# Rebalancing the last tile's pair-product evacuation and low-row DMA moves among the sync, scalar, vector and GpSimd engines

A Trainium2 kernel in raw Bass, reviewed for correctness before it was run.

## The reference

~~~python
import numpy as np
import jax
import jax.numpy as jnp
def _softmax(x, axis=-1):
    return jax.nn.softmax(x, axis=axis)
def _gelu(x):
    return jax.nn.gelu(x, approximate=True)
def _silu(x):
    return jax.nn.silu(x)
def _sigmoid(x):
    return jax.nn.sigmoid(x)
def _layernorm(x, axis=-1, eps=1e-05):
    m = jnp.mean(x, axis=axis, keepdims=True)
    v = jnp.var(x, axis=axis, keepdims=True)
    return (x - m) / jnp.sqrt(v + eps)
def _scatter_add(tgt, idx, src, axis=0):
    return tgt.at[idx].add(src)
def _segment_sum(src, seg, n):
    return jax.ops.segment_sum(src, seg, n)
kernel_name = 'mk_dlrm_tower_d1_rec_r8_766735'
def setup_inputs(seed: int=0):
    np.random.seed(seed)
    _w = jnp.asarray
    def _rec_inputs():
        import jax
        import jax.numpy as jnp
        _tk = jax.random.key(seed)
        ids = jnp.stack([jax.random.randint(jax.random.fold_in(_tk, 200 + f), (512,), 0, v, jnp.int32) for f, v in enumerate([12500, 125000, 1250, 12500, 1000, 1000, 1000, 12500, 12500, 1250, 12500, 1250, 1000, 1250, 1250, 1250, 1000, 12500, 1250, 12500, 12500, 1250, 1250, 1000, 1250, 1250])], axis=1)
        tbl_0 = 0.05 * jax.random.normal(jax.random.fold_in(_tk, 500 + 0), (12500, 128), jnp.float32)
        tbl_1 = 0.05 * jax.random.normal(jax.random.fold_in(_tk, 500 + 1), (125000, 128), jnp.float32)
        tbl_2 = 0.05 * jax.random.normal(jax.random.fold_in(_tk, 500 + 2), (1250, 128), jnp.float32)
        tbl_3 = 0.05 * jax.random.normal(jax.random.fold_in(_tk, 500 + 3), (12500, 128), jnp.float32)
        tbl_4 = 0.05 * jax.random.normal(jax.random.fold_in(_tk, 500 + 4), (1000, 128), jnp.float32)
        tbl_5 = 0.05 * jax.random.normal(jax.random.fold_in(_tk, 500 + 5), (1000, 128), jnp.float32)
        tbl_6 = 0.05 * jax.random.normal(jax.random.fold_in(_tk, 500 + 6), (1000, 128), jnp.float32)
        tbl_7 = 0.05 * jax.random.normal(jax.random.fold_in(_tk, 500 + 7), (12500, 128), jnp.float32)
        tbl_8 = 0.05 * jax.random.normal(jax.random.fold_in(_tk, 500 + 8), (12500, 128), jnp.float32)
        tbl_9 = 0.05 * jax.random.normal(jax.random.fold_in(_tk, 500 + 9), (1250, 128), jnp.float32)
        tbl_10 = 0.05 * jax.random.normal(jax.random.fold_in(_tk, 500 + 10), (12500, 128), jnp.float32)
        tbl_11 = 0.05 * jax.random.normal(jax.random.fold_in(_tk, 500 + 11), (1250, 128), jnp.float32)
        tbl_12 = 0.05 * jax.random.normal(jax.random.fold_in(_tk, 500 + 12), (1000, 128), jnp.float32)
        tbl_13 = 0.05 * jax.random.normal(jax.random.fold_in(_tk, 500 + 13), (1250, 128), jnp.float32)
        tbl_14 = 0.05 * jax.random.normal(jax.random.fold_in(_tk, 500 + 14), (1250, 128), jnp.float32)
        tbl_15 = 0.05 * jax.random.normal(jax.random.fold_in(_tk, 500 + 15), (1250, 128), jnp.float32)
        tbl_16 = 0.05 * jax.random.normal(jax.random.fold_in(_tk, 500 + 16), (1000, 128), jnp.float32)
        tbl_17 = 0.05 * jax.random.normal(jax.random.fold_in(_tk, 500 + 17), (12500, 128), jnp.float32)
        tbl_18 = 0.05 * jax.random.normal(jax.random.fold_in(_tk, 500 + 18), (1250, 128), jnp.float32)
        tbl_19 = 0.05 * jax.random.normal(jax.random.fold_in(_tk, 500 + 19), (12500, 128), jnp.float32)
        tbl_20 = 0.05 * jax.random.normal(jax.random.fold_in(_tk, 500 + 20), (12500, 128), jnp.float32)
        tbl_21 = 0.05 * jax.random.normal(jax.random.fold_in(_tk, 500 + 21), (1250, 128), jnp.float32)
        tbl_22 = 0.05 * jax.random.normal(jax.random.fold_in(_tk, 500 + 22), (1250, 128), jnp.float32)
        tbl_23 = 0.05 * jax.random.normal(jax.random.fold_in(_tk, 500 + 23), (1000, 128), jnp.float32)
        tbl_24 = 0.05 * jax.random.normal(jax.random.fold_in(_tk, 500 + 24), (1250, 128), jnp.float32)
        tbl_25 = 0.05 * jax.random.normal(jax.random.fold_in(_tk, 500 + 25), (1250, 128), jnp.float32)
        _rk = jax.random.fold_in(_tk, 7)
        r_dense = -0.000520686 + 1.00062 * jax.random.normal(jax.random.fold_in(_rk, 101), (512, 128), jnp.float32)
        W_top1 = 0.0456912 * jax.random.normal(jax.random.fold_in(_tk, 801), (479, 512), jnp.float32)
        W_top2 = 0.0441942 * jax.random.normal(jax.random.fold_in(_tk, 802), (512, 256), jnp.float32)
        W_top3 = 0.0625 * jax.random.normal(jax.random.fold_in(_tk, 803), (256, 1), jnp.float32)
        b_top1 = jnp.zeros((512,), jnp.float32)
        b_top2 = jnp.zeros((256,), jnp.float32)
        return (r_dense, ids, tbl_0, tbl_1, tbl_2, tbl_3, tbl_4, tbl_5, tbl_6, tbl_7, tbl_8, tbl_9, tbl_10, tbl_11, tbl_12, tbl_13, tbl_14, tbl_15, tbl_16, tbl_17, tbl_18, tbl_19, tbl_20, tbl_21, tbl_22, tbl_23, tbl_24, tbl_25, W_top1, b_top1, W_top2, b_top2, W_top3)
    r_dense, ids, tbl_0, tbl_1, tbl_2, tbl_3, tbl_4, tbl_5, tbl_6, tbl_7, tbl_8, tbl_9, tbl_10, tbl_11, tbl_12, tbl_13, tbl_14, tbl_15, tbl_16, tbl_17, tbl_18, tbl_19, tbl_20, tbl_21, tbl_22, tbl_23, tbl_24, tbl_25, W_top1, b_top1, W_top2, b_top2, W_top3 = _rec_inputs()
    def _L0_rec_setup():
        import jax, jax.numpy as jnp
        import numpy as np
        B, NUM_EMBS, D = (2048, 26, 128)
        key = jax.random.key(seed)
        k1, k2 = jax.random.split(key)
        dense = jax.random.normal(k1, (B, D), dtype=jnp.float32)
        embs = jax.random.normal(k2, (B, NUM_EMBS, D), dtype=jnp.float32)
        return {'dense': dense, 'embs': embs}
    _L0_rec_all = _L0_rec_setup()
    _L0_rec_in = {k: v for k, v in _L0_rec_all.items() if k in ()}
    del _L0_rec_all
    return {'r_dense': r_dense, 'ids': ids, 'tbl_0': tbl_0, 'tbl_1': tbl_1, 'tbl_2': tbl_2, 'tbl_3': tbl_3, 'tbl_4': tbl_4, 'tbl_5': tbl_5, 'tbl_6': tbl_6, 'tbl_7': tbl_7, 'tbl_8': tbl_8, 'tbl_9': tbl_9, 'tbl_10': tbl_10, 'tbl_11': tbl_11, 'tbl_12': tbl_12, 'tbl_13': tbl_13, 'tbl_14': tbl_14, 'tbl_15': tbl_15, 'tbl_16': tbl_16, 'tbl_17': tbl_17, 'tbl_18': tbl_18, 'tbl_19': tbl_19, 'tbl_20': tbl_20, 'tbl_21': tbl_21, 'tbl_22': tbl_22, 'tbl_23': tbl_23, 'tbl_24': tbl_24, 'tbl_25': tbl_25, 'W_top1': W_top1, 'b_top1': b_top1, 'W_top2': W_top2, 'b_top2': b_top2, 'W_top3': W_top3}
def reference(r_dense, ids, tbl_0, tbl_1, tbl_2, tbl_3, tbl_4, tbl_5, tbl_6, tbl_7, tbl_8, tbl_9, tbl_10, tbl_11, tbl_12, tbl_13, tbl_14, tbl_15, tbl_16, tbl_17, tbl_18, tbl_19, tbl_20, tbl_21, tbl_22, tbl_23, tbl_24, tbl_25, W_top1, b_top1, W_top2, b_top2, W_top3):
    import jax
    import jax.numpy as jnp
    def _L0_rec_ref(dense, embs):
        import jax, jax.numpy as jnp
        import numpy as np
        B, NUM_EMBS, D = (2048, 26, 128)
        T = jnp.concatenate([dense[:, None, :], embs], axis=1)
        N = T.shape[1]
        Z = jnp.einsum('bnd,bmd->bnm', T, T)
        iu0, iu1 = jnp.triu_indices(N, k=1)
        return Z[:, iu0, iu1]
    e = jnp.stack([tbl_0[ids[:, 0]], tbl_1[ids[:, 1]], tbl_2[ids[:, 2]], tbl_3[ids[:, 3]], tbl_4[ids[:, 4]], tbl_5[ids[:, 5]], tbl_6[ids[:, 6]], tbl_7[ids[:, 7]], tbl_8[ids[:, 8]], tbl_9[ids[:, 9]], tbl_10[ids[:, 10]], tbl_11[ids[:, 11]], tbl_12[ids[:, 12]], tbl_13[ids[:, 13]], tbl_14[ids[:, 14]], tbl_15[ids[:, 15]], tbl_16[ids[:, 16]], tbl_17[ids[:, 17]], tbl_18[ids[:, 18]], tbl_19[ids[:, 19]], tbl_20[ids[:, 20]], tbl_21[ids[:, 21]], tbl_22[ids[:, 22]], tbl_23[ids[:, 23]], tbl_24[ids[:, 24]], tbl_25[ids[:, 25]]], axis=1)
    z = _L0_rec_ref(r_dense, e)
    z = z.reshape(z.shape[0], -1)
    h = jnp.concatenate([z, r_dense], axis=1)
    h = jnp.maximum(h @ W_top1 + b_top1, 0.0)
    h = jnp.maximum(h @ W_top2 + b_top2, 0.0)
    y = h @ W_top3
    return y
_drawn_inputs = setup_inputs
def setup_inputs(seed=0):
    import zlib
    import numpy as np
    out = dict(_drawn_inputs(seed))
    spreads = {'b_top1': (0.0, 0.1), 'b_top2': (0.0, 0.1)}
    factors = {}
    for name, (base, spread) in spreads.items():
        noise = np.random.default_rng([zlib.crc32(name.encode()), seed]).standard_normal(out[name].shape)
        drawn = base * np.exp(spread * noise) if base else spread * noise
        out[name] = jnp.asarray(drawn.astype(out[name].dtype))
    for name, factor in factors.items():
        out[name] = (out[name] * factor).astype(out[name].dtype)
    return out
~~~

## The kernel before

This version passed the check below.

~~~python
from contextlib import ExitStack
import concourse.bass as bass
from concourse import mybir
P = 128
BATCH = 512
TILES = BATCH // P
D = 128
SIZES = [12500, 125000, 1250, 12500, 1000, 1000, 1000, 12500, 12500, 1250, 12500, 1250, 1000, 1250, 1250, 1250, 1000,
         12500, 1250, 12500, 12500, 1250, 1250, 1000, 1250, 1250]
FIELDS = len(SIZES)
PLACES = FIELDS + 1
PAD = 32
SAMPLES = 4
H1 = 512
H2 = 256
ONEHOT = [4, 5, 6, 12, 16, 23, 2, 9, 11, 13, 14, 15]
K_OH = len(ONEHOT)
OH_ROWS = P
OH_CHUNKS = [-(-SIZES[f] // OH_ROWS) for f in ONEHOT]
KINDS = sorted(set(OH_CHUNKS))
MOST = max(OH_CHUNKS)
TABLES = 5
VECTOR_ROWS = [(2, 2), (2, 3), (3, 0), (3, 2)]
IDS = 5
HEADED = 2
HEAD = 3
PARTS = 3
HOTS = 8
GROUP = 4
CHUNKS_PER_ROW = 3
CHUNKS_BEHIND = 14
GATHER_AFTER = {37: ("gram", 1), 38: ("burst", 2), 40: ("gram", 2), 41: ("burst", 3), 42: ("gram", 3),
                43: ("burst", 4), 44: ("gram", 4), 48: ("burst", 5), 50: ("gram", 5), 52: ("burst", 6), 53: ("gram", 6)}
ACT_EVERY = 5
RELU_INSIDE = (2, 1)
DENSE_AFTER = 5
COPIED_AFTER = 8
ROWS_AFTER = {4: [(0, 0)], 5: [(0, 1)], 6: [(0, 2)], 7: [(0, 3)], 8: [(1, 0)], 9: [(1, 1)]}
GATHERED = [f for f in range(FIELDS) if f not in ONEHOT]
PLACE_FIELDS = ONEHOT + GATHERED
FIRST = 1 + K_OH
ROW_TILES = TILES
LOOKUP_BANKS = 6
GROUPS = [(a, min(4, PLACES - a)) for a in range(FIRST, PLACES, 4)]
CHUNKS = 3
QUADS = P // PAD
LOW = FIELDS - QUADS * CHUNKS
SMALL = LOW - QUADS * CHUNKS
HIGH_ROWS = [LOW + CHUNKS * (g + 1) for g in range(QUADS)]
LOW_ROWS = [LOW - CHUNKS * g for g in range(QUADS)]
LOW_AT = [PAD - n for n in LOW_ROWS]
SMALL_AT = [PAD * (QUADS - SMALL + n) + HIGH_ROWS[QUADS - SMALL + n] for n in range(SMALL)]
MOVES = QUADS + SMALL
SCALAR_MOVES = 2
SHARED_MOVES = 3
PIECES = H2 // P
BLOCKS = H1 // P
BIAS_AT = PAD + HIGH_ROWS[1]
HALVES = 2
COUPLE = 2
COUPLED = PAD + FIELDS
GRAM_BANKS = 4
BANK = 512
QH = P // SAMPLES // HALVES
ACT_SAMPLES = 2
WARM_UP = 19
LOW_PARTS = {(i, OH_CHUNKS[i] // 2 + 1): (i + 1, 0, OH_CHUNKS[i + 1]) for i in range(1, K_OH - 1)}
LOW_PARTS.update({(0, 0): (0, 0, HEAD), (0, 4): (0, HEAD, OH_CHUNKS[0]), (0, 5): (1, 0, HEAD),
                  (1, 1): (1, HEAD, OH_CHUNKS[1])})
def timeline():
    steps = []
    for i in range(K_OH):
        steps.append(("onehot", 0, i))
        steps += [("rows", t, g) for t, g in ROWS_AFTER.get(i, [])]
    steps += [("rows", 1, 2), ("burst", 0, 0), ("rows", 1, 3), ("gram", 0, 0), ("rows", 2, 0), ("burst", 0, 1),
              ("dense", 0, 0), ("gram", 0, 1), ("burst", 1, 0), ("rows", 2, 1), ("gram", 1, 0), ("burst", 1, 1),
              ("gram", 1, 1), ("layer1", 0, 0), ("rows", 2, 2), ("layer1", 0, 1), ("rows", 2, 3), ("layer2", 0, 0),
              ("burst", 2, 0), ("gram", 2, 0), ("dense", 1, 0), ("burst", 2, 1), ("layer1", 1, 0), ("gram", 2, 1),
              ("layer1", 1, 1), ("rows", 3, 0), ("rows", 3, 1), ("dense", 2, 0), ("layer2", 1, 0), ("layer1", 2, 0),
              ("rows", 3, 2), ("layer1", 2, 1), ("rows", 3, 3), ("burst", 3, 0), ("gram", 3, 0), ("burst", 3, 1),
              ("gram", 3, 1), ("layer2", 2, 0), ("dense", 3, 0), ("layer1", 3, 0), ("layer2", 3, 0), ("turn", 0, 0),
              ("layer3", 3, 0)]
    return steps
STEPS = timeline()
def banks_filled(step):
    return sum(kind == "rows" for kind, _, _ in STEPS[:STEPS.index(step) + 1])
def rows_copied(n, vector):
    made = [(t, g) for kind, t, g in STEPS if kind == "rows"][:n]
    return sum((step in VECTOR_ROWS) == vector for step in made)
def first_hot(i):
    return sum(OH_CHUNKS[:i])
def ends_group(k):
    return k % GROUP == GROUP - 1 or k + 1 in [first_hot(i + 1) for i in range(K_OH)]
def groups_used(n):
    return sum(ends_group(k) for k in range(n - 1)) + 1
def chunks_first(j):
    return min(j * CHUNKS_PER_ROW - CHUNKS_BEHIND, first_hot(K_OH))
def split_parts(i, c):
    return i + min(i, HEADED) + (1 if i >= HEADED or c < HEAD else 2)
def by_both(t, u):
    return t == TILES - 1 and u % 2 == 1
def units_ready(t, u):
    if by_both(t, u):
        return u // 2 + 1
    return t + 1 + (u // 2 if t == TILES - 1 else 0)
def by_scalar(k):
    return k % ACT_EVERY == ACT_EVERY - 1
def hots_made(k, scalar):
    return sum(by_scalar(x) == scalar for x in range(k + 1))
def dlrm_tower(nc, dense, ids, ids_oh, tbls, small, w1, w2, tail, ends, out):
    f32, f32r, i32 = mybir.dt.float32, mybir.dt.float32r, mybir.dt.int32
    ALU, ACT = mybir.AluOpType, mybir.ActivationFunctionType
    with ExitStack() as ctx:
        def sb(name, shape, dt=f32):
            return ctx.enter_context(nc.sbuf_tensor(name, shape, dt))
        def pb(name, shape):
            return ctx.enter_context(nc.psum_tensor(name, shape, f32))
        def sem(name):
            return ctx.enter_context(nc.semaphore(name))
        idx = sb("idx", [P, TILES, len(GATHERED)], i32)
        dense_t = sb("dense_t", [D, BATCH])
        rows = sb("rows", [P, ROW_TILES, len(GATHERED), D])
        XT = sb("XT", [P, BATCH, PAD])
        Zt = sb("Zt", [P, TILES, CHUNKS, P])
        w1_sb = sb("w1_sb", [P, CHUNKS + 1, H1])
        w2_sb = sb("w2_sb", [P, BLOCKS, H2])
        tail_sb = sb("tail_sb", [P, 2, PIECES])
        ident = sb("ident", [P, P])
        h2 = sb("h2", [P, PIECES, P])
        ends_sb = sb("ends_sb", [P, 2, H2])
        h2_sum_sb = sb("h2_sum_sb", [P, H2])
        y_column = sb("y_column", [P, TILES - 1])
        y = sb("y", [1, P])
        y_rows = sb("y_rows", [TILES - 1, P])
        ids_bc = sb("ids_bc", [OH_ROWS, IDS, BATCH], i32)
        rownum_i = sb("rownum_i", [OH_ROWS, len(KINDS), MOST], i32)
        rownum = sb("rownum", [OH_ROWS, len(KINDS), MOST])
        minus_row = sb("minus_row", [OH_ROWS, len(KINDS), MOST])
        table = sb("table", [OH_ROWS, TABLES, MOST * D])
        t_hi = sb("t_hi", [OH_ROWS, PARTS, MOST * D], f32r)
        t_lo = sb("t_lo", [OH_ROWS, PARTS, MOST * D], f32r)
        hot = sb("hot", [OH_ROWS, HOTS, BATCH], f32r)
        apart = sb("apart", [OH_ROWS, 2, BATCH])
        Zlow = table.rearrange("p t w -> p (t w)")[0:LOW, 0:2 * LOW * P].rearrange("p (t n b) -> p t n b", t=2, n=LOW)
        h1 = apart.rearrange("p t (u b) -> p t u b", b=P)
        tp = pb("tp", [P, 2, BATCH])
        work = pb("work", [P, LOOKUP_BANKS, BANK])
        gr = work[:, 0:GRAM_BANKS, :].rearrange("p (h k) (q n) -> p h (k q) n", h=HALVES, n=COUPLE * PAD)
        l2 = work[:, GRAM_BANKS, :]
        l1 = work[:, GRAM_BANKS + 1, :].rearrange("p (u b) -> p u b", b=P)
        idx_in, dense_in, w1_in, w2_in = sem("idx_in"), sem("dense_in"), sem("w1_in"), sem("w2_in")
        ids_in = [sem(f"ids_in{i}") for i in range(K_OH)]
        tail_in = [sem(f"tail_in{i}") for i in range(HEADED)]
        table_in = [sem(f"table_in{i}") for i in range(K_OH)]
        rows_in = [[sem(f"rows_in{t}_{g}") for g in range(len(GROUPS))] for t in range(TILES)]
        low_in = [sem(f"low_in{t}") for t in range(TILES)]
        tail_in_last, ends_in = sem("tail_in_last"), sem("ends_in")
        low_in_pool, y_out = sem("low_in_pool"), sem("y_out")
        ident_zero, ident_ready, xt_ready, zt_ready = (
            sem("ident_zero"), sem("ident_ready"), sem("xt_ready"), sem("zt_ready"))
        iota_ready, rownum_ready = sem("iota_ready"), sem("rownum_ready")
        hi_ready, lo_ready, apart_ready = sem("hi_ready"), sem("lo_ready"), sem("apart_ready")
        hot_dve, hot_act, hot_used = sem("hot_dve"), sem("hot_act"), sem("hot_used")
        lookup_copied, last_copied, dense_copied = sem("lookup_copied"), sem("last_copied"), sem("dense_copied")
        tp_full, tp_act, tp_dve = sem("tp_full"), sem("tp_act"), sem("tp_dve")
        gram_full, gram_dve, gram_act = sem("gram_full"), sem("gram_dve"), sem("gram_act")
        burst_done = sem("burst_done")
        low_dve, low_act = sem("low_dve"), sem("low_act")
        l1_part, l1_full, h1_ready, l2_full = sem("l1_part"), sem("l1_full"), sem("h1_ready"), sem("l2_full")
        h1_act, h2_act = sem("h1_act"), sem("h2_act")
        h2_sum, h2_ready, l3_full, y_ready = sem("h2_sum"), sem("h2_ready"), sem("l3_full"), sem("y_ready")
        turn_full, rows_ready, last_ready = sem("turn_full"), sem("rows_ready"), sem("last_ready")
        def lookup_bank(i):
            return work[:, i % LOOKUP_BANKS, :]
        def l1_block(t, u):
            if t < TILES - 1:
                return l1[:, u, :]
            if u < COUPLE:
                return tp[:, u, 0:P]
            return work[:, u - COUPLE, 0:P]
        def l2_block(t, v):
            if t < TILES - 1:
                return l2[:, 0:H2] if t < TILES - 2 else work[:, GRAM_BANKS + 1, 0:H2]
            return work[:, GRAM_BANKS - 1 - v, 0:P]
        l3 = tp[0:1, 0, P:2 * P]
        y_turned = tp[0:TILES - 1, 1, P:2 * P]
        block = ctx.enter_context(nc.Block())
        def low_stars(queue, t, quadrants, moved):
            queue.wait_ge(low_dve, HALVES * (t + 1))
            queue.wait_ge(low_act, HALVES * (t + 1))
            queue.wait_ge(zt_ready, 1)
            for g in quadrants:
                n = LOW_ROWS[g]
                queue.dma_start(Zt[PAD * g + LOW_AT[g]:PAD * (g + 1), t, :, :].rearrange("n c b -> n (c b)"),
                                Zlow[0:n, t % 2, n - CHUNKS:n, :].rearrange("n c b -> n (c b)")).then_inc(moved, 16)
        @block.sync
        def _(sp):
            def table_ids(i):
                if i >= IDS:
                    sp.wait_ge(hot_used, groups_used(first_hot(i - IDS + 1)))
                sp.dma_start(ids_bc[:, i % IDS, :],
                             ids_oh[i, :, :]).then_inc(ids_in[i], 16)
            sp.dma_start(idx[:], ids.rearrange("p (t f) -> p t f", t=TILES)).then_inc(idx_in, 16)
            table_ids(0)
            for i in range(K_OH):
                n = OH_CHUNKS[i]
                if i >= TABLES:
                    sp.wait_ge(lo_ready, split_parts(i - TABLES, MOST))
                for part, (c0, c1) in enumerate([(0, HEAD), (HEAD, n)] if i < HEADED else [(0, n)]):
                    if i == 0 and part == 0:
                        continue
                    sp.dma_start(table[:, i % TABLES, c0 * D:c1 * D],
                                 small[i][:, c0 * D:c1 * D]).then_inc(table_in[i] if part == 0 else tail_in[i], 16)
                if i > 0:
                    table_ids(i)
                if i == DENSE_AFTER:
                    sp.dma_start(dense_t[:], dense).then_inc(dense_in, 16)
            sp.dma_start(w1_sb[:], w1).then_inc(w1_in, 16)
            sp.dma_start(w2_sb[:], w2.rearrange("(j p) k -> p j k", p=P)).then_inc(w2_in, 16)
            sp.dma_start(tail_sb[:], tail).then_inc(tail_in_last, 16)
            sp.dma_start(ends_sb[:], ends.broadcast_to((P, 2 * H2)).rearrange("p (e k) -> p e k", e=2)).then_inc(ends_in, 16)
            for t in range(TILES):
                low_stars(sp, t, range(QUADS - (SHARED_MOVES if t == TILES - 1 else SCALAR_MOVES)), low_in[t])
                for n, at in enumerate(SMALL_AT):
                    sp.dma_start(Zt[at:at + 1, t, n:SMALL, :],
                                 Zlow[n:n + 1, t % 2, n:SMALL, :]).then_inc(low_in[t], 16)
            sp.wait_ge(rows_ready, 1)
            sp.dma_start(out[0:(TILES - 1) * P, :].rearrange("(t p) o -> t (p o)", t=TILES - 1), y_rows[:]).then_inc(y_out, 16)
            sp.wait_ge(last_ready, 1)
            sp.dma_start(out[(TILES - 1) * P:BATCH, :].rearrange("p o -> o p"), y[:]).then_inc(y_out, 16)
            sp.wait_ge(y_out, 16 * 2)
        @block.gpsimd
        def _(pool):
            nc.gpsimd.memset(ident[:], 0.0).then_inc(ident_zero, 1)
            for v, n in enumerate(KINDS):
                nc.gpsimd.iota(rownum_i[:, v, :], pattern=[[1, MOST]], base=0,
                               channel_multiplier=n).then_inc(iota_ready, 1)
            pool.wait_ge(ident_zero, 1)
            nc.gpsimd.affine_select(out=ident[:], in_=ident[:], compare_op=ALU.not_equal, fill=1.0, base=0,
                                    pattern=[[-1, P]], channel_multiplier=1).then_inc(ident_ready, 1)
            nc.gpsimd.memset(Zt[:], 1.0).then_inc(zt_ready, 1)
            def row_turn(j):
                if 0 < chunks_first(j) and chunks_first(j - 1) < first_hot(K_OH):
                    pool.wait_ge(hot_used, groups_used(chunks_first(j)))
                if j in GATHER_AFTER:
                    kind, n = GATHER_AFTER[j]
                    if kind == "burst":
                        pool.wait_ge(burst_done, n)
                    else:
                        pool.wait_ge(gram_full, n)
            pool.wait_ge(idx_in, 16)
            for t in range(TILES):
                for g, (a, n) in enumerate(GROUPS):
                    for place in range(a, a + n):
                        f = PLACE_FIELDS[place - 1]
                        row_turn(t * len(GATHERED) + place - FIRST)
                        nc.gpsimd.indirect_dma_start(
                            rows[:, t, place - FIRST, :], None, tbls[f],
                            bass.IndirectOffsetOnAxis(ap=idx[:, t, place - FIRST:place - FIRST + 1], axis=0)).then_inc(rows_in[t][g], 16)
            low_stars(nc.gpsimd, TILES - 1, range(QUADS - SHARED_MOVES, QUADS), low_in_pool)
        @block.tensor
        def _(pe):
            banks, halves = 0, 0
            def from_dense(t, u):
                nc.tensor.matmul(l1_block(t, u), w1_sb[:, CHUNKS, u * P:(u + 1) * P], dense_t[:, t * P:(t + 1) * P],
                                 start=t == TILES - 1 or u == 0, stop=False)
            def from_pairs(t, u):
                for c in range(CHUNKS):
                    last = nc.tensor.matmul(l1_block(t, u), w1_sb[:, c, u * P:(u + 1) * P],
                                            Zt[:, t, c, :], start=False,
                                            stop=c == CHUNKS - 1 and (t == TILES - 1 or u == BLOCKS - 1))
                return last
            def couples(t, i, half, first, end):
                for q in range(first, end):
                    for s in range(0, SAMPLES, COUPLE):
                        b = t * P + (i * SAMPLES + s) * QH + COUPLE * q
                        last = nc.tensor.matmul(gr[PAD * s:PAD * s + COUPLED, half, q, 0:COUPLE * FIELDS],
                                                XT[:, b:b + COUPLE, :].rearrange("d s n -> d (s n)")[:, 0:COUPLED],
                                                XT[:, b:b + COUPLE, 1:PLACES], start=True, stop=True)
                return last
            def rows_moved(n):
                if rows_copied(n, False):
                    pe.wait_ge(tp_act, rows_copied(n, False))
                if rows_copied(n, True):
                    pe.wait_ge(tp_dve, rows_copied(n, True))
            pe.wait_ge(ident_ready, 1)
            for _ in range(WARM_UP):
                nc.tensor.transpose(l1[:, 0, :], ident[:], ident[:])
            for kind, t, i in STEPS:
                tile = slice(t * P, (t + 1) * P)
                bank = banks % 2
                if kind == "rows":
                    if banks >= 2:
                        rows_moved(banks - 1)
                    banks += 1
                if kind == "rows":
                    a, n = GROUPS[i]
                    pe.wait_ge(rows_in[t][i], 16 * n)
                    for j in range(n):
                        last = nc.tensor.transpose(tp[:, bank, j * P:(j + 1) * P],
                                                   rows[:, t, a + j - FIRST, :], ident[:])
                    last.then_inc(tp_full, 1)
                elif kind == "onehot":
                    n = OH_CHUNKS[i]
                    if i >= LOOKUP_BANKS:
                        pe.wait_ge(lookup_copied, i - LOOKUP_BANKS + 1)
                    bank = lookup_bank(i)
                    for c in range(n):
                        k = first_hot(i) + c
                        if c == 0 or (i < HEADED and c == HEAD):
                            pe.wait_ge(hi_ready, split_parts(i, c))
                            pe.wait_ge(lo_ready, split_parts(i, c))
                        pe.wait_ge(hot_act if by_scalar(k) else hot_dve, hots_made(k, by_scalar(k)))
                        nc.tensor.matmul(bank, t_hi[:, i % PARTS, c * D:(c + 1) * D], hot[:, k % HOTS, :],
                                         start=c == 0, stop=False)
                        last = nc.tensor.matmul(bank, t_lo[:, i % PARTS, c * D:(c + 1) * D],
                                                hot[:, k % HOTS, :], start=False, stop=c == n - 1)
                        if ends_group(k):
                            last.then_inc(hot_used, 1)
                elif kind == "burst":
                    rows_moved(banks_filled(("rows", t, len(GROUPS) - 1)))
                    if halves == 0:
                        pe.wait_ge(lookup_copied, K_OH - 1)
                        pe.wait_ge(last_copied, 1)
                        pe.wait_ge(dense_copied, 1)
                        pe.wait_ge(xt_ready, 1)
                    if halves >= HALVES:
                        pe.wait_ge(gram_dve, halves - HALVES + 1)
                        pe.wait_ge(gram_act, halves - HALVES + 1)
                    couples(t, i, halves % HALVES, 0, QH // 2).then_inc(burst_done, 1)
                elif kind == "gram":
                    couples(t, i, halves % HALVES, QH // 2, QH).then_inc(gram_full, 1)
                    halves += 1
                elif kind == "dense":
                    if t == 0:
                        pe.wait_ge(lookup_copied, K_OH)
                        pe.wait_ge(w1_in, 16)
                        pe.wait_ge(dense_in, 16)
                    elif t < TILES - 1:
                        pe.wait_ge(h1_ready, t)
                    else:
                        pe.wait_ge(gram_dve, HALVES * TILES - 1)
                        pe.wait_ge(gram_act, HALVES * TILES - 1)
                        rows_moved(banks)
                    for u in range(BLOCKS):
                        from_dense(t, u)
                elif kind == "layer1" and t == TILES - 1:
                    pe.wait_ge(gram_dve, HALVES * TILES)
                    pe.wait_ge(gram_act, HALVES * TILES)
                    pe.wait_ge(low_in[t], 16 * (MOVES - SHARED_MOVES))
                    pe.wait_ge(low_in_pool, 16 * SHARED_MOVES)
                    for u in range(BLOCKS):
                        from_pairs(t, u).then_inc(l1_full, 1)
                elif kind == "layer1":
                    if i == 0:
                        pe.wait_ge(gram_dve, HALVES * (t + 1))
                        pe.wait_ge(gram_act, HALVES * (t + 1))
                        pe.wait_ge(low_in[t], 16 * MOVES)
                    for u in range(i * BLOCKS // 2, (i + 1) * BLOCKS // 2):
                        last = from_pairs(t, u)
                    last.then_inc(l1_part, 1)
                elif kind == "layer2" and t < TILES - 1:
                    if t == 0:
                        pe.wait_ge(w2_in, 16)
                    elif t == 1:
                        pe.wait_ge(y_ready, 1)
                    pe.wait_ge(h1_ready, t + 1)
                    for u in range(BLOCKS):
                        last = nc.tensor.matmul(l2_block(t, 0), h1[:, t % 2, u, :], w2_sb[:, u, :], start=u == 0,
                                                stop=u == BLOCKS - 1)
                    last.then_inc(l2_full, 1)
                elif kind == "layer2":
                    for v in range(PIECES):
                        for u in range(BLOCKS):
                            if by_both(t, u):
                                pe.wait_ge(h1_act, units_ready(t, u))
                            else:
                                pe.wait_ge(h1_ready, units_ready(t, u))
                            last = nc.tensor.matmul(l2_block(t, v), w2_sb[:, u, v * P:(v + 1) * P],
                                                    h1[:, t % 2, u, :], start=u == 0, stop=u == BLOCKS - 1)
                        last.then_inc(l2_full, 1)
                elif kind == "layer3":
                    for v in range(PIECES):
                        if v == 0:
                            pe.wait_ge(h2_ready, 1)
                        else:
                            pe.wait_ge(h2_act, 1)
                        last = nc.tensor.matmul(l3, tail_sb[:, 1, v:v + 1], h2[:, v, :], start=v == 0,
                                                stop=v == PIECES - 1)
                    last.then_inc(l3_full, 1)
                elif kind == "turn":
                    pe.wait_ge(y_ready, TILES - 1)
                    nc.tensor.transpose(y_turned, y_column[:], ident[:]).then_inc(turn_full, 1)
        def column(s):
            return s % COUPLE * FIELDS
        def copy_low(copy, t, h, half, s):
            first = h * SAMPLES * QH + s // COUPLE * COUPLE * QH + s % COUPLE
            end = first + COUPLE * QH - 1
            return copy(Zlow[:, t % 2, :, first:end:COUPLE],
                        gr[PAD * s:PAD * s + LOW, half, :, column(s):column(s) + LOW].rearrange("n q m -> n m q"))
        def copy_high(copy, t, h, half, s):
            first = h * SAMPLES * QH + s // COUPLE * COUPLE * QH + s % COUPLE
            end = first + COUPLE * QH - 1
            for g, n in enumerate(HIGH_ROWS):
                last = copy(Zt[PAD * g:PAD * g + n, t, :, first:end:COUPLE],
                            gr[PAD * s:PAD * s + n, half, :, column(s) + n - CHUNKS:column(s) + n].rearrange("n q c -> n c q"))
            return last
        def copy_rows(copy, t, g):
            a, n = GROUPS[g]
            bank = (banks_filled(("rows", t, g)) - 1) % 2
            return copy(XT[:, t * P:(t + 1) * P, a:a + n],
                        tp[:, bank, 0:n * P].rearrange("p (n b) -> p b n", n=n))
        @block.scalar
        def _(act):
            halves = 0
            def high_part(i, c0, c1):
                act.wait_ge(tail_in[i] if i < HEADED and c0 else table_in[i], 16)
                if i >= PARTS:
                    act.wait_ge(hot_used, groups_used(first_hot(i - PARTS + 1)))
                nc.scalar.copy(t_hi[:, i % PARTS, c0 * D:c1 * D],
                               table[:, i % TABLES, c0 * D:c1 * D]).then_inc(hi_ready, 1)
            mine = [k for k in range(first_hot(K_OH)) if by_scalar(k)]
            table_of = [i for i in range(K_OH) for _ in range(OH_CHUNKS[i])]
            def mine_in(i):
                return [k for k in mine if table_of[k] == i]
            def distance(j):
                i = table_of[mine[j]]
                act.wait_ge(ids_in[i], 16)
                act.wait_ge(rownum_ready, 2)
                if j >= 2:
                    act.wait_ge(hot_act, j - 1)
                c = mine[j] - first_hot(i)
                nc.scalar.activation(apart[:, j % 2, :], ids_bc[:, i % IDS, :], ACT.Abs,
                                     bias=minus_row[:, KINDS.index(OH_CHUNKS[i]), c:c + 1]).then_inc(apart_ready, 1)
            def one_hot(k):
                j = mine.index(k)
                act.wait_ge(apart_ready, j + 1)
                if k >= HOTS:
                    act.wait_ge(hot_used, groups_used(k - HOTS + 1))
                nc.scalar.activation(hot[:, k % HOTS, :], apart[:, j % 2, :], ACT.Relu, bias=1.0,
                                     scale=-1.0).then_inc(hot_act, 1)
                if 0 < j < len(mine) - 1:
                    distance(j + 1)
            def copy_lookups(i):
                act.wait_ge(hot_used, groups_used(first_hot(i + 1)))
                if i == K_OH - 1:
                    nc.scalar.copy(XT[:, 0:P, 1 + i], lookup_bank(i)[:, 0:P]).then_inc(last_copied, 1)
                    nc.scalar.copy(XT[:, P:BATCH, 1 + i], lookup_bank(i)[:, P:BATCH]).then_inc(lookup_copied, 1)
                else:
                    nc.scalar.copy(XT[:, :, 1 + i], lookup_bank(i)).then_inc(lookup_copied, 1)
            nc.scalar.dma_start(table[:, 0, 0:HEAD * D], small[0][:, 0:HEAD * D]).then_inc(table_in[0], 16)
            high_part(0, 0, HEAD)
            distance(0)
            high_part(0, HEAD, OH_CHUNKS[0])
            one_hot(mine_in(0)[0])
            high_part(1, 0, HEAD)
            distance(1)
            high_part(1, HEAD, OH_CHUNKS[1])
            for kind, t, i in STEPS:
                if kind == "onehot":
                    rest = mine_in(i)[1:]
                    if rest and i < HEADED:
                        one_hot(rest[0])
                    if i < HEADED:
                        one_hot(mine_in(i + 1)[0])
                    if i + 2 < K_OH:
                        high_part(i + 2, 0, OH_CHUNKS[i + 2])
                    if rest and i >= HEADED:
                        one_hot(rest[0])
                    if i:
                        copy_lookups(i - 1)
                    for k in rest[1:]:
                        one_hot(k)
                    if HEADED <= i < K_OH - 1:
                        one_hot(mine_in(i + 1)[0])
                    if i == K_OH - 1:
                        copy_lookups(i)
                elif kind == "gram":
                    if halves == 0:
                        act.wait_ge(zt_ready, 1)
                    if i == 0 and t >= 2:
                        act.wait_ge(low_in[t - 2], 16 * MOVES)
                    act.wait_ge(gram_full, halves + 1)
                    first, second = range(SAMPLES - ACT_SAMPLES, SAMPLES)
                    copy_low(nc.scalar.copy, t, i, halves % HALVES, first)
                    copy_low(nc.scalar.copy, t, i, halves % HALVES, second).then_inc(low_act, 1)
                    if t == TILES - 1 and i == 1:
                        copy_high(nc.scalar.copy, t, 0, (halves - 1) % HALVES, second).then_inc(gram_act, 1)
                    copy_high(nc.scalar.copy, t, i, halves % HALVES, first)
                    if t < TILES - 1 or i == 1:
                        copy_high(nc.scalar.copy, t, i, halves % HALVES, second).then_inc(gram_act, 1)
                    if t < TILES - 1 and i == 1:
                        low_stars(nc.scalar, t, range(QUADS - SCALAR_MOVES, QUADS), low_in[t])
                    halves += 1
                elif kind == "rows" and (t, i) not in VECTOR_ROWS:
                    act.wait_ge(tp_full, banks_filled((kind, t, i)))
                    copy_rows(nc.scalar.copy, t, i).then_inc(tp_act, 1)
                elif kind == "layer1" and t == TILES - 1:
                    act.wait_ge(l2_full, t - 1)
                    for u in range(1, BLOCKS, 2):
                        act.wait_ge(l1_full, 1 + u)
                        nc.scalar.activation(h1[:, t % 2, u, :], l1_block(t, u), ACT.Relu).then_inc(h1_act, 1)
                elif kind == "layer2" and t == TILES - 1:
                    act.wait_ge(tail_in_last, 16)
                    act.wait_ge(l2_full, t + PIECES)
                    nc.scalar.activation(h2[:, 1, :], l2_block(t, 1), ACT.Relu,
                                         bias=tail_sb[:, 0, 1:2]).then_inc(h2_act, 1)
        @block.vector
        def _(dve):
            halves = 0
            nc.vector.memset(XT[:, :, PLACES:PAD], 0.0).then_inc(xt_ready, 1)
            dve.wait_ge(iota_ready, len(KINDS))
            nc.vector.tensor_copy(rownum[:], rownum_i[:]).then_inc(rownum_ready, 1)
            nc.vector.tensor_scalar(minus_row[:], rownum_i[:], -1.0, None, ALU.mult).then_inc(rownum_ready, 1)
            dve.wait_ge(rownum_ready, 2)
            def low_part(i, c0, c1):
                dve.wait_ge(hi_ready, split_parts(i, c0))
                if i >= PARTS:
                    dve.wait_ge(hot_used, groups_used(first_hot(i - PARTS + 1)))
                nc.vector.tensor_tensor(t_lo[:, i % PARTS, c0 * D:c1 * D], table[:, i % TABLES, c0 * D:c1 * D],
                                        t_hi[:, i % PARTS, c0 * D:c1 * D].bitcast(f32),
                                        ALU.subtract).then_inc(lo_ready, 1)
            def end_tile(t):
                if t == 0:
                    dve.wait_ge(ends_in, 16)
                else:
                    dve.wait_ge(y_ready, t)
                dve.wait_ge(l2_full, t + 1)
                nc.vector.tensor_tensor(h2_sum_sb[:], l2_block(t, 0), ends_sb[:, 0, :], ALU.add).then_inc(h2_sum, 1)
                dve.wait_ge(h2_sum, t + 1)
                nc.vector.scalar_tensor_tensor(out=h2_sum_sb[:], in0=h2_sum_sb[:], scalar=0.0, in1=ends_sb[:, 1, :],
                                               op0=ALU.max, op1=ALU.mult,
                                               accum_out=y_column[:, t:t + 1]).then_inc(y_ready, 1)
            def first_relu(t):
                if t >= 2:
                    dve.wait_ge(l2_full, t - 1)
                dve.wait_ge(l1_part, 2 * (t + 1))
                nc.vector.tensor_scalar(h1[:, t % 2, :, :], l1[:], 0.0, None, ALU.max).then_inc(h1_ready, 1)
            low_part(*LOW_PARTS[0, 0])
            for kind, t, i in STEPS:
                if kind == "onehot":
                    dve.wait_ge(ids_in[i], 16)
                    for c in range(OH_CHUNKS[i]):
                        if (i, c) in LOW_PARTS and i + c:
                            low_part(*LOW_PARTS[i, c])
                        k = first_hot(i) + c
                        if not by_scalar(k):
                            if k >= HOTS:
                                dve.wait_ge(hot_used, groups_used(k - HOTS + 1))
                            v = KINDS.index(OH_CHUNKS[i])
                            nc.vector.tensor_scalar(hot[:, k % HOTS, :], ids_bc[:, i % IDS, :],
                                                    rownum[:, v, c:c + 1], None,
                                                    ALU.is_equal).then_inc(hot_dve, 1)
                    if i == COPIED_AFTER:
                        dve.wait_ge(dense_in, 16)
                        nc.vector.tensor_copy(XT[:, :, 0], dense_t[:]).then_inc(dense_copied, 1)
                elif kind == "rows" and (t, i) in VECTOR_ROWS:
                    dve.wait_ge(tp_full, banks_filled((kind, t, i)))
                    copy_rows(nc.vector.tensor_copy, t, i).then_inc(tp_dve, 1)
                elif kind == "gram":
                    if halves == 0:
                        dve.wait_ge(zt_ready, 1)
                    if i == 0 and t >= 2:
                        dve.wait_ge(low_in[t - 2], 16 * MOVES)
                    dve.wait_ge(gram_full, halves + 1)
                    first, second = range(SAMPLES - ACT_SAMPLES)
                    copy_low(nc.vector.tensor_copy, t, i, halves % HALVES, first)
                    copy_low(nc.vector.tensor_copy, t, i, halves % HALVES, second).then_inc(low_dve, 1)
                    if (t, i) == RELU_INSIDE:
                        first_relu(t - 1)
                    if t == TILES - 1 and i == 1:
                        copy_high(nc.vector.tensor_copy, t, 0, (halves - 1) % HALVES, second).then_inc(gram_dve, 1)
                    copy_high(nc.vector.tensor_copy, t, i, halves % HALVES, first)
                    if t < TILES - 1 or i == 1:
                        copy_high(nc.vector.tensor_copy, t, i, halves % HALVES, second).then_inc(gram_dve, 1)
                    halves += 1
                elif kind == "layer1" and t < TILES - 1:
                    if i == 1 and t + 1 != RELU_INSIDE[0]:
                        first_relu(t)
                elif kind == "layer1":
                    dve.wait_ge(l2_full, t - 1)
                    for u in range(0, BLOCKS, 2):
                        dve.wait_ge(l1_full, 1 + u)
                        nc.vector.tensor_scalar(h1[:, t % 2, u, :], l1_block(t, u), 0.0, None,
                                                ALU.max).then_inc(h1_ready, 1)
                        if u == 0:
                            end_tile(TILES - 2)
                elif kind == "layer2" and t < TILES - 2:
                    end_tile(t)
                elif kind == "layer2" and t == TILES - 1:
                    dve.wait_ge(tail_in_last, 16)
                    dve.wait_ge(l2_full, t + 1)
                    nc.vector.tensor_scalar(h2[:, 0, :], l2_block(t, 0), tail_sb[:, 0, 0:1], 0.0,
                                            ALU.add, ALU.max).then_inc(h2_ready, 1)
                elif kind == "layer3":
                    dve.wait_ge(l3_full, 1)
                    nc.vector.tensor_copy(y[:], l3).then_inc(last_ready, 1)
                elif kind == "turn":
                    dve.wait_ge(turn_full, 1)
                    nc.vector.tensor_copy(y_rows[:], y_turned).then_inc(rows_ready, 1)
def kernel(**inputs):
    import numpy as np
    import concourse.bacc as bacc
    from concourse import mybir as mb
    from concourse.bass_utils import run_bass_kernel_spmd as run
    nc = bacc.Bacc("TRN2", target_bir_lowering=False, num_devices=1)
    place_of = {0: 0, **{f + 1: 1 + i for i, f in enumerate(PLACE_FIELDS)}}
    top1 = np.asarray(inputs["W_top1"])
    w1 = np.zeros((P, CHUNKS + 1, H1), top1.dtype)
    pairs = [sorted((place_of[n], place_of[m])) for n in range(PLACES) for m in range(n + 1, PLACES)]
    for row, (n, m) in enumerate(pairs):
        if m > LOW:
            g, c = divmod(m - LOW - 1, CHUNKS)
            w1[PAD * g + n, c] = top1[row]
        elif m > SMALL:
            g, c = divmod(m - SMALL - 1, CHUNKS)
            g = QUADS - 1 - g
            w1[PAD * g + LOW_AT[g] + n, c] = top1[row]
        else:
            w1[SMALL_AT[n], m - 1] = top1[row]
    w1[BIAS_AT, CHUNKS - 1] = np.asarray(inputs["b_top1"])
    w1[:, CHUNKS] = top1[len(pairs):]
    ids = np.asarray(inputs["ids"])
    arrays = {"dense": np.asarray(inputs["r_dense"]).T, "ids": ids[:, GATHERED].reshape(TILES, P, -1).transpose(1, 0, 2).reshape(P, -1), "ids_oh": np.broadcast_to(ids[:, ONEHOT].T[:, None, :], (K_OH, OH_ROWS, BATCH)), "w1": w1, "w2": inputs["W_top2"],
              "tail": np.stack([np.asarray(inputs["b_top2"]).reshape(PIECES, P).T,
                                np.asarray(inputs["W_top3"]).reshape(PIECES, P).T], axis=1),
              "ends": np.concatenate([np.asarray(inputs["b_top2"]).reshape(1, H2),
                                      np.asarray(inputs["W_top3"]).reshape(1, H2)], axis=1)}
    arrays.update({f"tbl_{f}": inputs[f"tbl_{f}"] for f in GATHERED})
    for i, f in enumerate(ONEHOT):
        padded = np.zeros((OH_ROWS * OH_CHUNKS[i], D), np.asarray(inputs[f"tbl_{f}"]).dtype)
        padded[:SIZES[f]] = np.asarray(inputs[f"tbl_{f}"])
        arrays[f"small_{i}"] = padded.reshape(OH_ROWS, OH_CHUNKS[i] * D)
    arrays = {n: np.ascontiguousarray(a) for n, a in arrays.items()}
    aps = {n: nc.dram_tensor(n, a.shape, mb.dt.from_np(a.dtype), kind="ExternalInput").ap() for n, a in arrays.items()}
    out = nc.dram_tensor("y_out_dram", (BATCH, 1), mb.dt.float32, kind="ExternalOutput").ap()
    dlrm_tower(nc, aps["dense"], aps["ids"], aps["ids_oh"], {f: aps[f"tbl_{f}"] for f in GATHERED},
               [aps[f"small_{i}"] for i in range(K_OH)], aps["w1"], aps["w2"], aps["tail"], aps["ends"], out)
    r = run(nc, [arrays], core_ids=[0])
    return r.results[0]["y_out_dram"]
~~~

## The change

The change shortens the tail of the last batch tile. The six SBUF-to-SBUF moves that complete `Zt` are now shared by three queues, two each on sync, scalar and GpSimd, and the scalar engine issues its pair as soon as the low rows are ready. To free the scalar engine for this, the postponed high-row copy of sample 3 from the first half of the last tile goes to the vector engine. `gram_act` is then raised at the end of each half, so the waits on the tensor engine keep their values.

~~~diff
--- before.py
+++ after.py
@@ -51,9 +51,9 @@
 LOW_AT = [PAD - n for n in LOW_ROWS]
 SMALL_AT = [PAD * (QUADS - SMALL + n) + HIGH_ROWS[QUADS - SMALL + n] for n in range(SMALL)]
 MOVES = QUADS + SMALL
 SCALAR_MOVES = 2
-SHARED_MOVES = 3
+SHARED_MOVES = 2
 PIECES = H2 // P
 BLOCKS = H1 // P
 BIAS_AT = PAD + HIGH_ROWS[1]
 HALVES = 2
@@ -192,8 +192,11 @@
             for g in quadrants:
                 n = LOW_ROWS[g]
                 queue.dma_start(Zt[PAD * g + LOW_AT[g]:PAD * (g + 1), t, :, :].rearrange("n c b -> n (c b)"),
                                 Zlow[0:n, t % 2, n - CHUNKS:n, :].rearrange("n c b -> n (c b)")).then_inc(moved, 16)
+        def small_star(queue, t, n):
+            at = SMALL_AT[n]
+            queue.dma_start(Zt[at:at + 1, t, n:SMALL, :], Zlow[n:n + 1, t % 2, n:SMALL, :]).then_inc(low_in[t], 16)
         @block.sync
         def _(sp):
             def table_ids(i):
                 if i >= IDS:
@@ -219,12 +222,11 @@
             sp.dma_start(w2_sb[:], w2.rearrange("(j p) k -> p j k", p=P)).then_inc(w2_in, 16)
             sp.dma_start(tail_sb[:], tail).then_inc(tail_in_last, 16)
             sp.dma_start(ends_sb[:], ends.broadcast_to((P, 2 * H2)).rearrange("p (e k) -> p e k", e=2)).then_inc(ends_in, 16)
             for t in range(TILES):
-                low_stars(sp, t, range(QUADS - (SHARED_MOVES if t == TILES - 1 else SCALAR_MOVES)), low_in[t])
-                for n, at in enumerate(SMALL_AT):
-                    sp.dma_start(Zt[at:at + 1, t, n:SMALL, :],
-                                 Zlow[n:n + 1, t % 2, n:SMALL, :]).then_inc(low_in[t], 16)
+                low_stars(sp, t, range(1 if t == TILES - 1 else QUADS - SCALAR_MOVES), low_in[t])
+                for n in range(1 if t == TILES - 1 else SMALL):
+                    small_star(sp, t, n)
             sp.wait_ge(rows_ready, 1)
             sp.dma_start(out[0:(TILES - 1) * P, :].rearrange("(t p) o -> t (p o)", t=TILES - 1), y_rows[:]).then_inc(y_out, 16)
             sp.wait_ge(last_ready, 1)
             sp.dma_start(out[(TILES - 1) * P:BATCH, :].rearrange("p o -> o p"), y[:]).then_inc(y_out, 16)
@@ -484,12 +486,14 @@
                     first, second = range(SAMPLES - ACT_SAMPLES, SAMPLES)
                     copy_low(nc.scalar.copy, t, i, halves % HALVES, first)
                     copy_low(nc.scalar.copy, t, i, halves % HALVES, second).then_inc(low_act, 1)
                     if t == TILES - 1 and i == 1:
-                        copy_high(nc.scalar.copy, t, 0, (halves - 1) % HALVES, second).then_inc(gram_act, 1)
-                    copy_high(nc.scalar.copy, t, i, halves % HALVES, first)
+                        low_stars(nc.scalar, t, range(1, QUADS - SHARED_MOVES), low_in[t])
+                        small_star(nc.scalar, t, 1)
+                    last = copy_high(nc.scalar.copy, t, i, halves % HALVES, first)
                     if t < TILES - 1 or i == 1:
-                        copy_high(nc.scalar.copy, t, i, halves % HALVES, second).then_inc(gram_act, 1)
+                        last = copy_high(nc.scalar.copy, t, i, halves % HALVES, second)
+                    last.then_inc(gram_act, 1)
                     if t < TILES - 1 and i == 1:
                         low_stars(nc.scalar, t, range(QUADS - SCALAR_MOVES, QUADS), low_in[t])
                     halves += 1
                 elif kind == "rows" and (t, i) not in VECTOR_ROWS:
@@ -568,9 +572,10 @@
                     copy_low(nc.vector.tensor_copy, t, i, halves % HALVES, second).then_inc(low_dve, 1)
                     if (t, i) == RELU_INSIDE:
                         first_relu(t - 1)
                     if t == TILES - 1 and i == 1:
-                        copy_high(nc.vector.tensor_copy, t, 0, (halves - 1) % HALVES, second).then_inc(gram_dve, 1)
+                        copy_high(nc.vector.tensor_copy, t, 0, (halves - 1) % HALVES, second)
+                        copy_high(nc.vector.tensor_copy, t, 0, (halves - 1) % HALVES, SAMPLES - 1).then_inc(gram_dve, 1)
                     copy_high(nc.vector.tensor_copy, t, i, halves % HALVES, first)
                     if t < TILES - 1 or i == 1:
                         copy_high(nc.vector.tensor_copy, t, i, halves % HALVES, second).then_inc(gram_dve, 1)
                     halves += 1
~~~

## The check

The check is the build for the chip, then a run in the instruction-level simulator with its race detector on. The run must end, and the outputs must be finite and agree with the reference within bounds. The ways it can end:

A. it passes
B. a data race: two accesses to the same memory (SBUF, PSUM or DRAM) that nothing orders, a PSUM bank conflict among them
C. a semaphore race: a wait that different increments can meet, or an increment or clear that is not ordered with a wait and can change what the wait sees
D. deadlock or hang: instructions wait on each other for ever, whether the build finds the cycle, the simulator stops, or the run times out
E. NaN or inf turns up in an output or on the way
F. wrong values: finite, but they differ from the reference by more than the check allows
G. a read of memory that was never written or still holds another tile's data, or an access out of bounds
H. the build refuses the kernel: no space, an operand or instruction that the hardware rules do not allow, or a check of the builder such as low-precision accumulation
I. the chip stops the program with an error

## The review, before the run

**Constants.** `LOW`=14, `SMALL`=2, `MOVES`=6, `QH`=16, `HIGH_ROWS`=[17,20,23,26], `LOW_AT`=[18,21,24,27], `SMALL_AT`=[87,122].

**Move counts, t=3.** Sync issues quadrant 0 and small 0. Scalar issues `range(1, QUADS - SHARED_MOVES)`, which is quadrant 1, and small 1. That makes 4 moves, 64 on `low_in[3]`, against `16 * (MOVES - SHARED_MOVES)` = 64. GpSimd issues quadrants 2 and 3, so 32 against 32. Both waits ask for the full total, so no partial mix of increments can meet them. For t<3 it is still 4 + 2 moves, 96. Safe.

**`small_star` without its own wait.** On both queues it follows `low_stars`, which waits for `low_dve` 8, `low_act` 8 and `zt_ready`. Safe.

**Deadlock.** Scalar now waits for `low_dve` 8 before its last high copies. Vector reaches 8 after `gram_full` 8. The tensor engine gets there needing only `gram_act`/`gram_dve` ≥ 6 (`halves`=7). No cycle.

**`gram_act` and `gram_dve`.** Scalar gives 6 for t<3, 7 at the end of (3,0) and 8 at the end of (3,1). Vector gives 6, then 7 after the new sample-3 copy, then 8. `dense` for t=3 overwrites work banks 0 and 1, which are half 0. It waits for 7 on both, which covers every reader of half 0. `layer1` waits for 8 on both. Safe.

**Zt and Zlow.** Sample 2 (scalar) and sample 3 (vector) write interleaved columns with step 2, disjoint by element. The earlier version already had such unordered interleaving in `XT[:, :, 0]` against `XT[:, :, 1 + i]`. DMA rows 53–63 and 122 miss the high rows 32–51 and 96–121. `Zlow` reuse is still guarded by `low_in[t - 2]`.

**Indices of the moved copy.** `(halves - 1) % HALVES` = 0, h=0, `SAMPLES - 1` = 3, column offset 26, partitions from 96. These are the operands scalar used before. Operand legality and values look right.

**PSUM bank sharing, the least trusted place.** Until now vector read only samples 0 and 1 (partitions 0–63), and scalar only samples 2 and 3 (64–127). In these reads the two engines shared gram banks but never a quadrant. The new line breaks that split:

`copy_high(nc.vector.tensor_copy, t, 0, (halves - 1) % HALVES, SAMPLES - 1).then_inc(gram_dve, 1)`

Vector now reads banks 0 and 1 in quadrant 96–127. Scalar's `copy_low(nc.scalar.copy, t, i, halves % HALVES, second)` at (3,0) reads the same banks and quadrant, at columns 26–39 against 40–51.

To order them, vector would need a wait that follows scalar's (3,0) work. Its only wait here is `gram_full` 8. Behind that, the tensor engine has seen `gram_act` ≥ 6, which is scalar's (2,1), and `tp_act` for rows before (3,0). Scalar's copy raises `low_act` to 7, and vector never waits on `low_act` or `gram_act`. Nothing orders the pair.

The Trainium skill's PSUM page counts two engines on one bank and quadrant as a collision even when both only read, at disjoint columns too. In time the reads probably sit far apart: 32 more matmuls, two low copies and four high copies come before vector's read. A checker that looks for overlap in time would therefore stay silent. One that asks for an ordering, and counts reads, would report it. A `dve.wait_ge(gram_act, HALVES * TILES - 1)` before the copy would close it.

**Numerics and initialisation.** The same values reach the same places, and both engines copy fp32. No new read of unwritten memory.

Chances: A 45%, B 48%, C 2%, D 1%, E 0.5%, F 1%, G 0.5%, H 1%, I 1%.

Forecast: B.

## The result

The version failed with a data race.

~~~text
PsumBankConflict: PSUM bank conflict (core 0): DVE READ(work) and the earlier Activation READ(work) both use PSUM bank 2, partitions 96-127, and nothing orders them: the earlier instruction is Activation instruction #150 and engine DVE is only synchronized with Activation instructions through #148. Two engines may not access one 2048-byte PSUM bank within the same 32-partition quadrant at the same time, reads included and whether or not their bytes overlap (here partitions 96-109 on Activation and 96-112 on DVE): the bank is one single-ported RAM per partition and the hardware does not arbitrate. On trn2 the NEFF runs to completion and NRT reports TRAINIUM_NC_ERROR_TYPE_PSUM_COLLISION (NRT_EXEC_COMPLETED_WITH_ERR, code 1004), a colliding read can return corrupted data and a colliding Activation or DVE write is mostly dropped; measured for every pairing of a PE write, an Activation read or write and a DVE read or write in one block, clean across quadrants and across banks. Order the two with a semaphore wait, or put them on different banks. (neuron-cc's scheduler fences such pairs, in a pass concourse does not run; Tile serializes the accesses to each PSUM bank.)
Prior Instruction I-1558 : ACT TensorCopy out=[dt.float32@table_set+1825:[[6400, 14], [128, 14], [2, 16]]] in=[dt.float32@work_set+294938:[[3072, 14], [1, 14], [64, 16]]]  update:S[low_act]++1
Current Instruction I-1920 : DVE TensorCopy out=[dt.float32@Zt_set+1185:[[1536, 17], [128, 3], [2, 16]]] in=[dt.float32@work_set+294952:[[3072, 17], [1, 3], [64, 16]]] 
~~~

## The repair

A later version passed the same check. Against the failing version:

~~~diff
--- before.py
+++ after.py
@@ -574,6 +574,7 @@
                         first_relu(t - 1)
                     if t == TILES - 1 and i == 1:
                         copy_high(nc.vector.tensor_copy, t, 0, (halves - 1) % HALVES, second)
+                        dve.wait_ge(low_act, halves)
                         copy_high(nc.vector.tensor_copy, t, 0, (halves - 1) % HALVES, SAMPLES - 1).then_inc(gram_dve, 1)
                     copy_high(nc.vector.tensor_copy, t, i, halves % HALVES, first)
                     if t < TILES - 1 or i == 1:
~~~

## Why

**The lines.** The change removes this copy from the scalar engine and gives it to the vector engine, in the second half of the last tile:

`copy_high(nc.vector.tensor_copy, t, 0, (halves - 1) % HALVES, SAMPLES - 1).then_inc(gram_dve, 1)`

Sample 3 sits at partition `PAD * s` = 96. Before the change only the scalar engine read samples 2 and 3 of `gr`, so program order separated this copy from the scalar engine's other reads there. The vector engine read only partitions 0–63 of `gr`. The new line is its first `gr` read in quadrant 96–127, and no wait came with it.

**Which instructions.** The operands fix both ends.
- The `work` row has 3072 elements, and 96 × 3072 + 26 = 294938, which is column `column(3)` = 26 of half 0. The output offset 1825 is 14 × 128 + 33, with 33 = `first` for h=0, s=3. This is the scalar engine's low copy of sample 3.
- On the vector side, 294952 is 14 columns further, 26 + 17 − 3 = 40, the first high group (17 rows). Its output 1185 is 3 × 384 + 33, so t=3, h=0.
- `tp` takes two banks, so the message's PSUM bank 2 fits the first bank of `work`, where half 0 begins.

**Why #148.** Count the scalar stream, DMA starts included and waits not:
- 1 table load, 14 high parts, 21 distances, 21 one-hots and 13 lookup copies make 70.
- 12 row copies, 60 copies for six halves and 6 DMA starts make 148. The last is the row copy of (3,3).
- The two low copies of (3,0) are then 149 and 150.

The vector engine's only link at that place is `gram_full` 8. Before it, the tensor engine waited in the burst of (3,0) for all 12 `tp_act`, which covers #148. The burst of (3,1) asks for the same `tp_act` count and for `gram_act` 6, which is older. The scalar engine signals #150 through `low_act`, for which the vector engine did not wait. So nothing orders the pair.

**The repair.** Its one line is `dve.wait_ge(low_act, halves)`, before the sample 3 copy. `halves` is 7 there, and `low_act` rises once per half, so 7 is the increment attached to #150.

That is enough. The scalar engine's remaining (3,0) work is the high copy of sample 2, on partitions 64–89, another quadrant. Its (3,1) copies read half 1, in other banks. Its later reads of layer 1 results follow the tensor engine's waits on `gram_dve`.

The line cures the fault. It adds a true completion wait and hides nothing from the checker. It closes no cycle, since the scalar engine needs only `gram_full` 7 and `low_in[1]` to reach that increment, and the repaired version passed.

**What is not involved.** `SHARED_MOVES`, `small_star`, the split of the moves over three queues and the new place of the `gram_act` increment are the same in the repaired version, which passed.

**Not settled.** No run shows whether the two reads overlapped in time, or whether any output value was wrong. The message reports only missing order.

## On a chip

It could do harm: the tool message and the Trainium skill's PSUM page both say that two engines reading one bank and quadrant at the same time collide, disjoint columns included, with status 1004 and possibly corrupted reads. Whether it would happen here depends on timing that no run shows. The code puts the tensor engine's next half and several vector copies between the two reads, so an overlap would need the scalar engine to run late.

## The review in hindsight

The review was right, and named the line, the quadrant, the pair of copies and the missing semaphore. The deciding step was to list which engine read which partitions of the gram banks before the change. It then followed the vector engine's only wait, `gram_full` 8, back to what the tensor engine had seen of the scalar engine. The tool's #148 agrees with its "`tp_act` for rows before (3,0)".

Its chances were close, 48% to 45%, because it thought a checker might look only for overlap in time. The message judges by order: "nothing orders them".

Its suggested wait, `gram_act` at 7, would also follow the scalar engine's low copy, but later than needed, since it includes the high copy of sample 2. That form was not run. The repair's `low_act` at 7 is the earliest signal that covers the conflicting read.

## What to carry to other kernels

When a PSUM read moves from one engine to another, list the engines that touch each bank and 32-partition quadrant before and after the move. Program order on the old engine may have been the only ordering there was. Reads against reads count, and so do disjoint columns. Look for a wait on a semaphore that the other engine raises on its last earlier access to that bank and quadrant, and for an order between the moved read and that engine's later accesses there. A semaphore from the producer of the data does not by itself order two consumers; it does so only as far as the producer had already waited for the other one.
